# A change to a kernel

A Trainium2 kernel in raw Bass. Each change is traced through the code before it is run; then its result is given, and at the end why.

## The inputs

From the reference program:

~~~python
kernel_name = 'mk_macaron_d2_jaxref_r8_3ea459'
~~~

The reference program's inputs, by name, type and shape:

~~~text
L0_attn_hidden_states: float32 [4, 512, 256]
L0_attn_Wq: float32 [256, 256]
L0_attn_Wk: float32 [256, 256]
L0_attn_Wv: float32 [256, 256]
L0_attn_Wo: float32 [256, 256]
L0_ffn_wq_gate: int32 [704, 256]
L0_ffn_s_gate: float32 [704]
L0_ffn_wq_up: int32 [704, 256]
L0_ffn_s_up: float32 [704]
L0_ffn_wq_down: int32 [256, 704]
L0_ffn_s_down: float32 [256]
L1_attn_Wq: float32 [256, 256]
L1_attn_Wkv: float32 [256, 128]
L1_attn_Wo: float32 [256, 256]
L1_attn_bo: float32 [256]
L1_ffn_w1: float32 [704, 256]
L1_ffn_w2: float32 [704, 256]
L1_ffn_w3: float32 [256, 704]
~~~

## The kernel

This version passes the check below. Parts that the changes do not touch are left out, as marked.

~~~python
import concourse.bass as bass
from concourse import mybir
from contextlib import ExitStack
F32 = mybir.dt.float32
F16 = mybir.dt.float16
BF16 = mybir.dt.bfloat16
I32 = mybir.dt.int32
ACT = mybir.ActivationFunctionType
ALU = mybir.AluOpType
AX = mybir.AxisListType
P = 128
NB = 4
T = 512
NT = 4
D = 256
HID = 704
NH = 16
FC = 6
XS = 16.0
HS = 16.0
WS = 64.0
CS = 16.0
QROWS = 97
class Queue:
    def __init__(self, name, sem):
        self.name, self.sem, self.count, self.items, self.seen = name, sem, 0, [], {}
    def wait(self, tokens):
        for t in tokens:
# ... lines 29 to 34 left out
            if self.seen.get(id(sem), 0) < value:
                self.seen[id(sem)] = value
                self.items.append(lambda e, s=sem, v=value: e.wait_ge(s, v))
    def do(self, fn, *after, inc=True):
        self.wait(after)
        if not inc:
            self.items.append(fn)
            return None
        self.count += 1
        self.items.append(lambda e, f=fn: f(e).then_inc(self.sem, 1))
        return (self.sem, self.count)
    def dma(self, out, in_, group, *after):
        self.wait(after)
        group.count += 16
        self.items.append(lambda e, s=group.sem: e.dma_start(out, in_).then_inc(s, 16))
    def replay(self, e):
        for f in self.items:
            f(e)
class Group:
    def __init__(self, sem):
        self.sem, self.count = sem, 0
    @property
    def done(self):
        return (self.sem, self.count)
class Ring:
    def __init__(self, bufs):
        self.bufs = bufs
        self.idle = [(i, []) for i in range(len(bufs))]
    def take(self):
        i, after = self.idle.pop(0)
# ... lines 65 to 78 stand in the diff
    with ctx:
        def sb(name, shape, dt=F32):
            return ctx.enter_context(nc.sbuf_tensor(name, shape, dt))
        def sem(name):
            return ctx.enter_context(nc.semaphore(name))
        X = sb("X", [P, NB * NT, D])
        WGU = [sb(f"WGU{l}", [P, 2, 2 * HID], F16) for l in range(2)]
        WD = [sb(f"WD{l}", [P, FC, D], F16) for l in range(2)]
        SGU = sb("SGU", [P, 2, FC])
        SGH = sb("SGH", [P, FC])
        SUH = sb("SUH", [P, FC])
        SD = sb("SD", [P, D])
        NQKV = [768, 384]
        WA = [sb(f"WA{l}", [P, 2, 2, NQKV[l]], F16) for l in range(2)]
        WO = [sb(f"WO{l}", [P, 2, 4, D], F16) for l in range(2)]
        ROPE = sb("ROPE", [P, 2, T])
        MASK = sb("MASK", [P, 2, P], BF16)
        ID = sb("ID", [P, P])
        IDH = sb("IDH", [P, P], BF16)
        ONE = sb("ONE", [P, P])
        LN = [[sb(f"XN{i}", [P, NT, D]), sb(f"ST{i}", [P, NT, 6]), sb(f"MV{i}", [P, NT, 2]),
               sb(f"VE{i}", [P, NT]), sb(f"YR{i}", [P, NT]), sb(f"AR{i}", [P, NT])] for i in range(2)]
# ... lines 101 to 110 stand in the diff
        MX = sb("MX", [P, 4, 4, NT])
        NM = sb("NM", [16, 4, P], F16)
        PB = [sb(f"PB{i}", [P, 2, 5 * T]) for i in range(2)]
# ... lines 114 to 123 stand in the diff
        STB = Ring(banks[5:7])
        PVB = Ring(banks[7:8])
        pe = Queue("pe", sem("s_pe"))
        ve = Queue("ve", sem("s_ve"))
        ac = Queue("ac", sem("s_ac"))
        po = Queue("po", sem("s_po"))
        sp = Queue("sp", None)
        stores = []
        def group(name):
            return Group(sem(name))
        g_const = group("g_const")
        sp.dma(X[:, 0:NT, :], x_in[:, 0:NT, :], g_const)
        sp.dma(ID[:, :], ident, g_const)
        g_w0 = group("g_w0")
        raw = [PB[l][:, :, :].rearrange("p a n -> p (a n)") for l in range(2)]
        rawi = raw[0][:, 0:4 * HID + FC * D].bitcast(I32)
        rgu = raw[1][:, 0:4 * HID].rearrange("p (k n) -> p k n", k=2)
        rd = raw[1][:, 4 * HID:4 * HID + FC * D].rearrange("p (c n) -> p c n", c=FC)
        rgui = rawi[:, 0:4 * HID].rearrange("p (k n) -> p k n", k=2)
        rdi = rawi[:, 4 * HID:].rearrange("p (c n) -> p c n", c=FC)
        sp.dma(rgui, gu0, g_w0)
        sp.dma(rdi, wd0, g_w0)
        sp.dma(SGU[:, :, :], sgu0, g_w0)
        sp.dma(SD[:, :], sd0, g_w0)
        g_x = group("g_x")
        sp.dma(X[:, NT:, :], x_in[:, NT:, :], g_x)
        g_a0 = group("g_a0")
# ... lines 151 to 157 stand in the diff
        sp.dma(ROPE[:, :, :], rope, g_c2)
        sp.dma(MASK[:, :, :], mask, g_c2)
        sp.dma(IDH[:, :], identh, g_c2)
        z_sq = po.do(lambda e: e.memset(SQ[:, :, :], 0.0))
        z_sk = po.do(lambda e: e.memset(SK[:, :, :], 0.0))
        z_k1 = po.do(lambda e: e.memset(SK[96:97, :, :], 1.0), z_sk)
        z_v = po.do(lambda e: e.memset(V[:, :, :, 16:32], 1.0), z_k1)
        z_one = po.do(lambda e: e.memset(ONE[:, :], 1.0))
        w_gu0 = ve.do(lambda e: e.tensor_scalar(WGU[0][:, :, :], rgui, -128.0, None, ALU.add), g_w0.done)
        w_d0 = ve.do(lambda e: e.tensor_scalar(WD[0][:, :, :], rdi, -128.0, None, ALU.add))
        w_sg = ve.do(lambda e: e.tensor_scalar(SGH[:, :], SGU[:, 0, :], 0.5 / XS, None, ALU.mult))
        w_su = ve.do(lambda e: e.scalar_tensor_tensor(SUH[:, :], SGU[:, 0, :], 0.5 * HS / (XS * XS),
                                                      SGU[:, 1, :], ALU.mult, ALU.mult))
        w_ffn = [[w_gu0, w_d0, w_sg, w_su], None]
        def attention_weights(l, loaded):
            n = NQKV[l]
            hi = ac.do(lambda e: e.activation(WA[l][:, 0, :, :], ra[l], ACT.Copy, scale=WS), loaded)
            lo = ve.do(lambda e: e.scalar_tensor_tensor(WA[l][:, 1, :, :], ra[l], WS, WA[l][:, 0, :, :],
# ... lines 176 to 180 left out
        w_att = [None, None]
        zeroed = []
        def ternary_weights():
# ... lines 184 to 198 left out
            i, bank, after = DENSE.take()
# ... lines 200 to 205 left out
            last, got = None, []
            for k in range(2):
                u = []
                for i in range(2):
                    u.append(ve.do(lambda e, k=k, i=i: e.tensor_scalar(
                        TB[:, i * HID:(i + 1) * HID], rgu[:, k, i * HID:(i + 1) * HID],
                        GS[:, 3 + i:4 + i], None, ALU.is_lt), t6, last))
                for i in range(2):
                    last = ve.do(lambda e, k=k, i=i: e.scalar_tensor_tensor(
                        WGU[1][:, k, i * HID:(i + 1) * HID], rgu[:, k, i * HID:(i + 1) * HID], GS[:, i:i + 1],
                        TB[:, i * HID:(i + 1) * HID], ALU.is_gt, ALU.subtract), u)
                got.append(last)
                yield 300
            for k in range(2):
                src = rd[:, 3 * k:3 * k + 3, :].rearrange("p c n -> p (c n)")
                u = ve.do(lambda e, s=src: e.tensor_scalar(TB[:, 0:768], s, GS[:, 5:6], None, ALU.is_lt), last)
                last = ve.do(lambda e, s=src, k=k: e.scalar_tensor_tensor(
                    WD[1][:, 3 * k:3 * k + 3, :].rearrange("p c n -> p (c n)"), s, GS[:, 2:3], TB[:, 0:768],
                    ALU.is_gt, ALU.subtract), u)
                got.append(last)
            w_ffn[1] = got
            yield 300
# ... lines 228 to 238 stand in the diff
            y = ve.do(lambda e: e.tensor_scalar(YR[:, :].bitcast(I32), AR[:, :].bitcast(I32), -1.0, 1597463007.0,
                                                ALU.mult, ALU.add), s)
            for _ in range(3):
# ... lines 242 to 250 stand in the diff
                i, bank, after = DENSE.take()
                for t in range(NT):
                    tr = pe.do(lambda e, k=k, t=t, bank=bank: e.transpose(
                        bank[:, t * P:(t + 1) * P], XN[:, t, k * P:(k + 1) * P], ID[:, :]),
                        xn[t], g_const.done, after, inc=t == NT - 1)
                trs.append(tr)
                hi = ac.do(lambda e, k=k, bank=bank: e.activation(xt[0][:, k, :], bank[:, :], ACT.Copy), tr, after_xt)
                lo = ve.do(lambda e, k=k, bank=bank: e.tensor_tensor(xt[1][:, k, :], bank[:, :], xt[0][:, k, :],
                                                                    ALU.subtract), hi, after_xt)
                DENSE.free(i, hi, lo)
                parts += [hi, lo]
                yield 440
# ... lines 263 to 272 stand in the diff
                w = T // 2 if half else T
                got = []
                for u in range(2):
                    i, bank, after = DENSE.take()
                    for j in range(2):
                        for k in range(2):
                            col = u * HID + c * P
                            first, last = j == 0 and k == 0, j == 1 and k == 1
                            if half:
                                for z in range(2):
                                    m = pe.do(lambda e, z=z, j=j, k=k, col=col, bank=bank, first=first, last=last:
                                              e.matmul(bank[64 * z:64 * z + 64, 0:256], WGU[l][:, k, col:col + 64],
                                                       xt[j][:, k, 256 * z:256 * z + 256], start=first, stop=last),
                                              x_parts, w_ffn[l], after, inc=last and z == 1)
                            else:
                                m = pe.do(lambda e, j=j, k=k, col=col, bank=bank, first=first, last=last:
                                          e.matmul(bank[:, :], WGU[l][:, k, col:col + P], xt[j][:, k, :],
# ... lines 290 to 293 left out
                r, _, after_h = H2.take()
                if l == 0:
                    th = ac.do(lambda e, c=c, r=r, bg=bg, w=w: e.activation(TH[:, r, 0:w], bg[:, 0:w], ACT.Tanh,
                                                                            scale=SGH[:, c:c + 1]), mg, after_h)
                    t1 = ve.do(lambda e, r=r, bg=bg, w=w: e.scalar_tensor_tensor(
                        TH[:, r, 0:w], TH[:, r, 0:w], 1.0, bg[:, 0:w], ALU.add, ALU.mult), th, mg, after_h)
                    h = ve.do(lambda e, c=c, r=r, bu=bu, w=w: e.scalar_tensor_tensor(
                        TH[:, r, 0:w], bu[:, 0:w], SUH[:, c:c + 1], TH[:, r, 0:w], ALU.mult, ALU.mult), mu, t1)
                    DENSE.free(ig, th, t1)
                else:
                    th = ac.do(lambda e, r=r, bg=bg, w=w: e.activation(TH[:, r, 0:w], bg[:, 0:w], ACT.Tanh,
                                                                       scale=0.5 / XS), mg, after_h)
                    h = ve.do(lambda e, r=r, bu=bu, w=w: e.scalar_tensor_tensor(
                        TH[:, r, 0:w], TH[:, r, 0:w], 1.0, bu[:, 0:w], ALU.add, ALU.mult), th, mu, after_h)
                    DENSE.free(ig, th)
                DENSE.free(iu, h)
                hi = ac.do(lambda e, c=c, r=r, w=w: e.activation(HH[0][:, c, 0:w], TH[:, r, 0:w], ACT.Copy),
                           h, ffn_free["HH"])
                lo = po.do(lambda e, c=c, r=r, w=w: e.tensor_tensor(HH[1][:, c, 0:w], TH[:, r, 0:w],
                                                                   HH[0][:, c, 0:w], ALU.subtract), hi, h)
                H2.free(r, lo, hi)
# ... lines 315 to 321 stand in the diff
                for q in range(2):
                    t = 2 * pair + q
                    z = t // 2
                    steps = [(c, j) for c in range(FC) for j in range(2)]
                    for s, (c, j) in enumerate(steps):
                        if c < FC - 1:
                            lhs, rhs = HH[j][:, c, t * P:(t + 1) * P], WD[l][:, c, :]
                        else:
                            lhs = HH[j][64 * z:64 * z + 64, c, (t % 2) * P:(t % 2 + 1) * P]
                            rhs = WD[l][64 * z:64 * z + 64, c, :]
                        m = pe.do(lambda e, lhs=lhs, rhs=rhs, bank=bank, q=q, s=s:
                                  e.matmul(bank[:, q * D:(q + 1) * D], lhs, rhs, start=s == 0, stop=s == 11),
# ... lines 334 to 347 stand in the diff
                    DENSE.free(i, y)
                new.append(y)
                yield 2700
# ... lines 351 to 379 stand in the diff
                               m, after_q)
                    DENSE.free(i, qf)
                    sh = ve.do(lambda e, r=r: e.stream_shuffle(QS[:, r, :], QF[:, r, :], [v ^ 8 for v in range(32)]),
                               qf, after_q)
                    s2 = po.do(lambda e, r=r: e.tensor_tensor(QS[:, r, :], QS[:, r, :], ROPE[:, 1, :], ALU.mult),
                               sh, g_c2.done)
# ... lines 386 to 567 stand in the diff
                           g_si.done, outs)
                hi = ac.do(lambda e, g=g: e.activation(CH[0][:, g, :], OT[:, g, :], ACT.Copy, scale=CS), cc, free["CH"])
# ... lines 570 to 578 stand in the diff
                for q in range(2):
                    t = 2 * pair + q
                    steps = [(g, jc, jw) for jc, jw in TERMS for g in range(4)]
                    for s, (g, jc, jw) in enumerate(steps):
                        m = pe.do(lambda e, g=g, jc=jc, jw=jw, t=t, q=q, s=s, bank=bank: e.matmul(
                            bank[:, q * D:(q + 1) * D], CH[jc][:, g, t * P:(t + 1) * P], WO[l][:, jw, g, :],
# ... lines 585 to 633 stand in the diff
        def _(e):
            sp.replay(e)
        @block.tensor
        def _(e):
            pe.replay(e)
        @block.vector
        def _(e):
            ve.replay(e)
        @block.scalar
        def _(e):
            ac.replay(e)
        @block.gpsimd
        def _(e):
            po.replay(e)
def kernel(**inputs):
    import numpy as np
    import concourse.bacc as bacc
    from concourse.bass_utils import run_bass_kernel_spmd
# ... lines 652 to 687 left out
        for _ in range(3):
# ... lines 689 to 694 left out
    alibi_q = np.ascontiguousarray(np.stack(sl + sq, 0))
    kk = np.broadcast_to(np.arange(T).astype(np.float16), (4, T))
    alibi_k = np.ascontiguousarray(np.stack([kk] * 3 + [np.ones((4, T), np.float16)] * 3, 0))
# ... lines 698 to 721 left out
    scratch = nc.dram_tensor("scratch", (2, P, 64), F32, kind="Internal").ap()
# ... lines 723 to 727 left out
~~~

## The check

Each version is built for the chip and then run in the instruction-level simulator with its race detector on. The run must end, and the outputs must be finite and agree with the reference within bounds. A version can fail by a data race, a semaphore race, a deadlock, NaN or inf, wrong values, a read of memory that it has not written, or a refusal by the build. The simulator fills memory that was never written with NaN and refuses most reads of bytes that still belong to an earlier tile.

## Change 1, to the kernel above

~~~diff
--- before.py
+++ after.py
@@ -65,14 +65,36 @@
         return i, self.bufs[i], after
     def free(self, i, *tokens):
         self.idle.append((i, list(tokens)))
-def interleave(*streams):
-    live = [[0.0, w, g] for w, g in streams]
+def interleave(streams):
+    clock = {n: 0.0 for n in streams}
+    share = {n: w for n, (w, _) in streams.items()}
+    live = {n: g for n, (_, g) in streams.items()}
+    blocked = set()
+    now, idle = 0.0, 0
     while live:
-        s = min(live, key=lambda r: r[0] / r[1])
+        ready = [n for n in live if n not in blocked]
+        if not ready:
+            idle += 1
+            assert idle < 4, "every stream waits for another"
+            blocked.clear()
+            continue
+        n = min(ready, key=lambda m: clock[m])
+        now = max(now, clock[n])
         try:
-            s[0] += next(s[2])
+            cost = next(live[n])
         except StopIteration:
-            live.remove(s)
+            del live[n]
+            blocked.clear()
+            continue
+        if cost is None:
+            blocked.add(n)
+            clock[n] = now
+            continue
+        idle = 0
+        for m in blocked:
+            clock[m] = max(clock[m], now)
+        blocked.clear()
+        clock[n] = max(clock[n], now - 3000.0) + (cost / share[n] if cost > 0 else -cost)
 def macaron_kernel(nc, x_in, wqkv0, wo0, gu0, sgu0, wd0, sd0, wqkv1, wo1, gu1, wd1,
                    rope, mask, ident, identh, alibi_q, alibi_k, scratch, out):
     ctx = ExitStack()
@@ -101,10 +123,10 @@
         XT = [[sb(f"XT{i}{j}", [P, 2, T], F16) for j in range(2)] for i in range(2)]
         TH = sb("TH", [P, 2, T])
         HH = [sb(f"HH{j}", [P, FC, T], F16) for j in range(2)]
-        DT = sb("DT", [P, 2, T])
         QF = sb("QF", [P, 2, T])
         QS = sb("QS", [P, 2, T])
-        QP = [sb(f"QP{j}", [P, 4, T], F16) for j in range(2)]
+        QPB = sb("QPB", [P, 2, 2, T], F16)
+        CH = [sb(f"CH{j}", [P, 4, T], F16) for j in range(2)]
         SQ = sb("SQ", [QROWS, NH, T], F16)
         SK = sb("SK", [QROWS, NH, T], F16)
         V = sb("V", [P, NT, NH, 32])
@@ -114,10 +136,9 @@
         OT = sb("OT", [P, 4, T])
         DC = sb("DC", [P, 64])
         RB = sb("RB", [P, 4, T])
-        CH = QP
         GA = sb("GA", [P, 3, 22])
         GS = sb("GS", [P, 6])
-        TB = QP[1][:, :, :].rearrange("p c t -> p (c t)")
+        TB = CH[1][:, :, :].rearrange("p c t -> p (c t)")
         banks = [ctx.enter_context(nc.psum_tensor(f"B{i}", [P, T], F32)) for i in range(8)]
         DENSE = Ring(banks[0:3])
         MAXB = Ring(banks[3:5])
@@ -151,7 +172,7 @@
         ra = [OT[:, 0:3, :].rearrange("p g t -> p (g t)").rearrange("p (k n) -> p k n", k=2),
               raw[0][:, 4 * HID + FC * D:].rearrange("p (k n) -> p k n", k=2)]
         ro = [RB[:, 0:2, :].rearrange("p g t -> p (g t)").rearrange("p (c n) -> p c n", c=4),
-              QP[0][:, :, :].rearrange("p c t -> p (c t)").bitcast(F32).rearrange("p (c n) -> p c n", c=4)]
+              CH[0][:, :, :].rearrange("p c t -> p (c t)").bitcast(F32).rearrange("p (c n) -> p c n", c=4)]
         sp.dma(ra[0], wqkv0, g_a0)
         sp.dma(ro[0], wo0, g_a0)
         g_c2 = group("g_c2")
@@ -228,11 +249,19 @@
         XTR = Ring(XT)
         x_ready = [[g_const.done]] + [[g_const.done, g_x.done] for _ in range(3)]
         LNR = Ring(LN)
-        def layer_norm(b, lag):
+        def layer_norm(b, lag, fine=False):
             slot, (XN, ST6, MV, VE, YR, AR), after_ln = LNR.take()
             st = [ve.do(lambda e, i=i: e.bn_stats(ST6[:, i, :], X[:, NT * b + i, :]), x_ready[b], after_ln)
                   for i in range(NT)]
             mv = [ve.do(lambda e, i=i: e.bn_aggr(MV[:, i, :], ST6[:, i, :]), st[i]) for i in range(NT)]
+            if fine:
+                p1 = ve.do(lambda e: e.tensor_reduce(
+                    XN[:, 0, 0:64], X[:, NT * b:NT * b + NT, :].rearrange("p t (a c) -> p (t a) c", c=16),
+                    AX.X, ALU.add), x_ready[b], after_ln)
+                p2 = ve.do(lambda e: e.tensor_reduce(
+                    XN[:, 1, 0:NT], XN[:, 0, 0:64].rearrange("p (t a) -> p t a", t=NT), AX.X, ALU.add), p1, after_ln)
+                mv.append(ve.do(lambda e: e.tensor_scalar(MV[:, :, 0], XN[:, 1, 0:NT], 1.0 / D, None, ALU.mult),
+                                p2, mv))
             q = ve.do(lambda e: e.tensor_scalar(VE[:, :], MV[:, :, 1], 1e-5, 1.0 / (XS * XS), ALU.add, ALU.mult), mv)
             s = ve.do(lambda e: e.tensor_scalar(AR[:, :].bitcast(I32), VE[:, :].bitcast(I32), 1, None,
                                                 ALU.logical_shift_right), q)
@@ -242,9 +271,9 @@
                 a = ve.do(lambda e: e.scalar_tensor_tensor(AR[:, :], YR[:, :], -0.5, YR[:, :], ALU.mult, ALU.mult), y)
                 a = ve.do(lambda e: e.tensor_tensor(AR[:, :], AR[:, :], VE[:, :], ALU.mult), a)
                 y = ve.do(lambda e: e.scalar_tensor_tensor(YR[:, :], AR[:, :], 1.5, YR[:, :], ALU.add, ALU.mult), a)
-            xn = [po.do(lambda e, i=i: e.tensor_scalar(XN[:, i, :], X[:, NT * b + i, :], MV[:, i, 0:1], YR[:, i:i + 1],
+            xn = [ve.do(lambda e, i=i: e.tensor_scalar(XN[:, i, :], X[:, NT * b + i, :], MV[:, i, 0:1], YR[:, i:i + 1],
                                                        ALU.subtract, ALU.mult), y) for i in range(NT)]
-            yield lag
+            yield -lag
             n, xt, after_xt = XTR.take()
             parts, trs = [], []
             for k in range(2):
@@ -263,10 +292,9 @@
             LNR.free(slot, trs, xn[-1])
             return n, xt, parts, xn
         H2 = Ring([0, 1])
-        D2 = Ring([0, 1])
         ffn_free = {"HH": []}
         def ffn(b, l):
-            n, xt, x_parts, x_read = yield from layer_norm(b, 2500)
+            n, xt, x_parts, x_read = yield from layer_norm(b, 4000, l == 0)
             ready = []
             for c in range(FC):
                 half = c == FC - 1
@@ -315,7 +343,7 @@
                 ready += [hi, lo]
                 yield 870 if half else 1740
             XTR.free(n, mu)
-            yield 1500
+            yield -3500
             new = []
             for pair in range(2):
                 i, bank, after = DENSE.take()
@@ -334,14 +362,14 @@
                                   ready, w_ffn[l], after, inc=s == 11)
                 xv = X[:, NT * b + 2 * pair:NT * b + 2 * pair + 2, :].rearrange("p t n -> p (t n)")
                 if l == 0:
-                    r, _, after_d = D2.take()
+                    r, _, after_d = H2.take()
                     sdb = SD[:, :].unsqueeze(1).to_broadcast([P, 2, D])
                     d = ve.do(lambda e, r=r, bank=bank, sdb=sdb: e.scalar_tensor_tensor(
-                        DT[:, r, :].rearrange("p (t n) -> p t n", t=2), bank[:, :].rearrange("p (t n) -> p t n", t=2),
+                        TH[:, r, :].rearrange("p (t n) -> p t n", t=2), bank[:, :].rearrange("p (t n) -> p t n", t=2),
                         0.5 / HS, sdb, ALU.mult, ALU.mult), m, after_d)
                     DENSE.free(i, d)
-                    y = po.do(lambda e, r=r, xv=xv: e.tensor_tensor(xv, xv, DT[:, r, :], ALU.add), d, x_read)
-                    D2.free(r, y)
+                    y = po.do(lambda e, r=r, xv=xv: e.tensor_tensor(xv, xv, TH[:, r, :], ALU.add), d, x_read)
+                    H2.free(r, y)
                 else:
                     y = ve.do(lambda e, xv=xv, bank=bank: e.scalar_tensor_tensor(
                         xv, bank[:, :], 0.25 / XS, xv, ALU.mult, ALU.add), m, x_read)
@@ -351,29 +379,33 @@
             ffn_free["HH"] = [m]
             x_ready[b] = new
         Q2 = Ring([0, 1])
+        QPR = Ring([0, 1])
         PR = Ring(PB)
-        free = {k: [] for k in ("QP", "SQ", "SQM", "SK", "V", "MX", "NM", "OT", "DC", "RB", "CH", "SCR")}
-        consts = {"alibi": None}
         TERMS = [(0, 0), (0, 1), (1, 0)]
-        def attention(b, l):
-            KH = NH if l == 0 else 4
-            n, xt, x_parts, x_read = yield from layer_norm(b, 2500)
-            inv = 1.0 / (XS * WS)
-            g_st = group(f"g_st{l}{b}")
-            def project(cols, width, w):
+        inv = 1.0 / (XS * WS)
+        ATT = [(b, l) for l in range(2) for b in range(NB)]
+        fronts, valued, cores, tails, quads_done = set(), set(), set(), set(), set()
+        att = [{} for _ in ATT]
+        free = {"SQ": [[] for _ in range(4)], "SK": [[] for _ in range(4)], "V": [], "MX": [[]] * 4, "NM": [[]] * 4,
+                "OT": [[]] * 4, "DC": [], "RB": [], "CH": [], "SCR": [[], []]}
+        def khead(l, h):
+            return h if l == 0 else h % 4
+        def front(n):
+            b, l = ATT[n]
+            slot, xt, x_parts, x_read = yield from layer_norm(b, 4000)
+            groups = [group(f"g_st{n}{i}") for i in range(2)]
+            order = (0, 2, 1, 3) if l == 0 else (2, 0, 1)
+            for c in order:
+                width = 64 if (l == 1 and c == 2) else P
                 i, bank, after = DENSE.take()
                 for s, (jw, jx) in enumerate(TERMS):
                     for k in range(2):
-                        m = pe.do(lambda e, jw=jw, jx=jx, k=k, s=s: e.matmul(
-                            bank[0:width, :], WA[l][:, jw, k, cols:cols + width], xt[jx][:, k, :],
+                        m = pe.do(lambda e, c=c, jw=jw, jx=jx, k=k, s=s, width=width, bank=bank: e.matmul(
+                            bank[0:width, :], WA[l][:, jw, k, c * P:c * P + width], xt[jx][:, k, :],
                             start=s == 0 and k == 0, stop=s == 2 and k == 1),
-                            x_parts, w, after, inc=s == 2 and k == 1)
-                return i, bank, m
-            nq = 4 if l == 0 else 3
-            parts = []
-            for c in range(nq):
-                width = 64 if (l == 1 and c == 2) else P
-                i, bank, m = project(c * P, width, w_att[l])
+                            x_parts, w_att[l], after, inc=s == 2 and k == 1)
+                rq, _, after_p = QPR.take()
+                QP = [QPB[:, rq, j, :] for j in range(2)]
                 if l == 0:
                     r, _, after_q = Q2.take()
                     qf = ac.do(lambda e, r=r, bank=bank: e.activation(QF[:, r, :], bank[:, :], ACT.Copy, scale=inv),
@@ -386,182 +418,199 @@
                     c2 = ve.do(lambda e, r=r: e.tensor_tensor(QF[:, r, :], QF[:, r, :], ROPE[:, 0, :], ALU.mult),
                                sh, g_c2.done)
                     ad = ve.do(lambda e, r=r: e.tensor_tensor(QF[:, r, :], QF[:, r, :], QS[:, r, :], ALU.add), s2, c2)
-                    hi = ac.do(lambda e, c=c, r=r: e.activation(QP[0][:, c, :], QF[:, r, :], ACT.Copy),
-                               ad, free["QP"])
-                    lo = po.do(lambda e, c=c, r=r: e.tensor_tensor(QP[1][:, c, :], QF[:, r, :], QP[0][:, c, :],
-                                                                  ALU.subtract), hi, free["QP"])
+                    hi = ac.do(lambda e, r=r, QP=QP: e.activation(QP[0], QF[:, r, :], ACT.Copy), ad, after_p)
+                    lo = po.do(lambda e, r=r, QP=QP: e.tensor_tensor(QP[1], QF[:, r, :], QP[0], ALU.subtract),
+                               hi, after_p)
                     Q2.free(r, hi, lo)
                 else:
-                    hi = ac.do(lambda e, c=c, w=width, bank=bank: e.activation(
-                        QP[0][0:w, c, :], bank[0:w, :], ACT.Copy, scale=inv), m, free["QP"])
-                    lo = ve.do(lambda e, c=c, w=width, bank=bank: e.scalar_tensor_tensor(
-                        QP[1][0:w, c, :], bank[0:w, :], inv, QP[0][0:w, c, :], ALU.mult, ALU.subtract),
-                        hi, free["QP"])
+                    hi = ac.do(lambda e, width=width, bank=bank, QP=QP: e.activation(
+                        QP[0][0:width], bank[0:width, :], ACT.Copy, scale=inv), m, after_p)
+                    lo = ve.do(lambda e, width=width, bank=bank, QP=QP: e.scalar_tensor_tensor(
+                        QP[1][0:width], bank[0:width, :], inv, QP[0][0:width], ALU.mult, ALU.subtract),
+                        hi, after_p)
                     DENSE.free(i, hi, lo)
+                yield 1300
                 is_q = c < 2
-                blocks = ((0, 0), (1, 1), (2, 0)) if is_q else ((0, 0), (1, 0), (2, 1))
-                heads = (8 * c if is_q else (8 * (c - 2) if l == 0 else 0), 4 if width == 64 else 8)
-                for blk, j in blocks:
-                    dst = (SQ if is_q else SK)[16 * blk:16 * blk + 16, heads[0]:heads[0] + heads[1], :]
-                    sp.dma(dst, QP[j][0:width, c, :], g_st, (hi, lo)[j], free["SQ" if is_q else "SK"],
-                           z_sq, z_k1)
-                yield 1300
-            stacked = g_st.done
-            free["QP"] = [stacked]
+                h0 = 8 * (c % 2) if (is_q or l == 0) else 0
+                nh = 4 if width == 64 else 8
+                need = (n - 1, 3) if (not is_q and l == 1) else (n - 1, (h0 + nh) // 4 - 1)
+                while n and need not in quads_done:
+                    yield None
+                g = groups[h0 // 8]
+                was = free["SQ" if is_q else "SK"]
+                before = [was[q] for q in range(4)] if (not is_q and l == 1) else [was[h0 // 4], was[(h0 + nh - 1) // 4]]
+                for blk, j in (((0, 0), (1, 1), (2, 0)) if is_q else ((0, 0), (1, 0), (2, 1))):
+                    dst = (SQ if is_q else SK)[16 * blk:16 * blk + 16, h0:h0 + nh, :]
+                    sp.dma(dst, QP[j][0:width], g, (hi, lo)[j], before, z_sq, z_k1)
+                QPR.free(rq, g.done)
+            if n == NB:
+                while (n - 1, 3) not in quads_done:
+                    yield None
+                g = group("g_ali")
+                sp.dma(SQ[48:54, :, :], alibi_q, g, free["SQ"])
+                sp.dma(SK[48:54, 0:4, :], alibi_k, g, free["SK"])
+                consts.append(g.done)
+            att[n].update(slot=slot, xt=xt, stacked=[g.done for g in groups], x_read=x_read, x_parts=x_parts)
+            fronts.add(n)
+        def values(n):
+            b, l = ATT[n]
+            xt = att[n]["xt"]
+            KH = NH if l == 0 else 4
             v0 = 2 * D if l == 0 else 320
             vw = 16 * KH
-            per = T // vw if vw < T else 1
-            per = min(per, NT)
-            v_ready = []
+            per = min(T // vw, NT)
+            got = []
             for t0 in range(0, NT, per):
                 i, bank, after = DENSE.take()
                 for t in range(t0, t0 + per):
                     for s, (jw, jx) in enumerate(TERMS):
                         for k in range(2):
-                            m = pe.do(lambda e, t0=t0, jw=jw, jx=jx, k=k, s=s, t=t, bank=bank: e.matmul(
+                            m = pe.do(lambda e, jw=jw, jx=jx, k=k, s=s, t=t, t0=t0, bank=bank: e.matmul(
                                 bank[:, (t - t0) * vw:(t - t0 + 1) * vw], xt[jx][:, k, t * P:(t + 1) * P],
                                 WA[l][:, jw, k, v0:v0 + vw],
                                 start=s == 0 and k == 0, stop=s == 2 and k == 1),
-                                after, inc=s == 2 and k == 1)
-                vv = ac.do(lambda e, per=per, t0=t0, bank=bank: e.activation(
+                                att[n]["x_parts"], w_att[l], after, inc=s == 2 and k == 1)
+                vv = ac.do(lambda e, t0=t0, bank=bank: e.activation(
                     V[:, t0:t0 + per, 0:KH, 0:16],
                     bank[:, 0:per * vw].rearrange("p (t h d) -> p t h d", t=per, h=KH), ACT.Copy, scale=inv),
-                    m, free["V"])
+                    m, free["V"], z_v)
                 DENSE.free(i, vv)
-                v_ready.append(vv)
+                got.append(vv)
                 yield 1300
-            XTR.free(n, m)
-            def khead(h):
-                return h if l == 0 else h % 4
-            maxed = {}
-            def max_pass(g):
-                got = []
-                for t in range(NT):
-                    per = [4, 2, 1, 1][t]
-                    kw = (t + 1) * P
-                    for h0 in range(0, 4, per):
-                        i, bank, after = MAXB.take()
-                        for a in range(per):
-                            h = 4 * g + h0 + a
-                            pe.do(lambda e, a=a, h=h, t=t, kw=kw, bank=bank: e.matmul(
-                                bank[:, a * kw:(a + 1) * kw], SQ[0:96, h, t * P:(t + 1) * P],
-                                SK[0:96, khead(h), 0:kw], start=a == 0, stop=False, skip_group_check=True),
-                                stacked, consts["alibi"] if l else None, z_k1, after, inc=False)
-                        for a in range(per):
-                            m = pe.do(lambda e, a=a, t=t, kw=kw, bank=bank: e.matmul(
-                                bank[:, a * kw + t * P:(a + 1) * kw], IDH[:, :], MASK[:, 0, :],
-                                start=False, stop=True, skip_group_check=True), g_c2.done, inc=a == per - 1)
-                        r = ve.do(lambda e, g=g, h0=h0, t=t, per=per, kw=kw, bank=bank: e.tensor_reduce(
-                            MX[:, g, h0:h0 + per, t], bank[:, 0:per * kw].rearrange("p (a k) -> p a k", a=per),
-                            AX.X, ALU.max, negate=True), m, free["MX"])
-                        MAXB.free(i, r)
-                        got.append(r)
-                        yield 330
-                i, bank, after = MAXB.take()
-                tr = pe.do(lambda e, bank=bank: e.transpose(bank[0:16, 0:P], MX[:, g, :, :].rearrange("p h t -> p (h t)"),
-                                                 ID[:, :]), got, after)
-                nm = ac.do(lambda e, bank=bank: e.activation(NM[:, g, :], bank[0:16, 0:P], ACT.Copy), tr, free["NM"])
-                MAXB.free(i, nm)
-                gr = group(f"g_nm{l}{b}{g}")
-                sp.dma(SQ[96:97, 4 * g:4 * g + 4, :].rearrange("o h (t q) -> o (h t) q", t=NT), NM[:, g, :], gr,
-                       nm, free["SQM"], z_sq)
-                maxed[g] = (gr.done, tr)
-            LAYOUT = [(0, 0), (0, 1), (0, 2), (1, 0), (1, 1)]
-            exps = {}
-            def place(a, kb):
-                return [(0, 0), (T, 0), (2 * T, 0), (T + 384, 0)][kb][0] + (
-                    0 if a == 0 else (3 * T if kb != 2 else 256))
-            def st_pass(g):
-                slot, pbuf, after_p = PR.take()
-                got = []
-                for pr in range(2):
-                    h = 4 * g + 2 * pr
-                    todo = [[(0, 0)], [(0, 1), (0, 3)], [(0, 2), (1, 2)], [(1, 0)], [(1, 1), (1, 3)]]
-                    for s, items in enumerate(todo):
-                        i, bank, after = STB.take()
-                        at = 0
-                        cols = []
-                        for a, kb in items:
-                            w = T - kb * P
-                            pe.do(lambda e, a=a, kb=kb, w=w, at=at, bank=bank, h=h: e.matmul(
-                                bank[:, at:at + w], SK[0:QROWS, khead(h + a), kb * P:(kb + 1) * P],
-                                SQ[0:QROWS, h + a, kb * P:T], start=at == 0, stop=False, skip_group_check=True),
-                                maxed[g][0], after, inc=False)
-                            assert place(a, kb) == s * T + at
-                            cols.append(at)
-                            at += w
-                        for at in cols:
-                            m = pe.do(lambda e, at=at, bank=bank: e.matmul(
-                                bank[:, at:at + P], IDH[:, :], MASK[:, 1, :], start=False, stop=True,
-                                skip_group_check=True), inc=at == cols[-1])
-                        ex = ac.do(lambda e, pr=pr, s=s, bank=bank, pbuf=pbuf: e.activation(
-                            pbuf[:, pr, s * T:(s + 1) * T], bank[:, :], ACT.Exp, scale=0.25), m, after_p)
-                        STB.free(i, ex)
-                        got.append(ex)
-                        yield 330
-                exps[g] = (slot, pbuf, got, m)
-            outs = []
-            def pv_pass(g):
-                slot, pbuf, got, _ = exps[g]
-                i, bank, after = PVB.take()
-                for kb in range(NT):
-                    for a in range(4):
-                        at = place(a % 2, kb)
+            XTR.free(att[n]["slot"], m)
+            att[n]["v"] = got
+            valued.add(n)
+        def max_pass(n, g):
+            b, l = ATT[n]
+            got = []
+            stacked = [att[n]["stacked"][g // 2 if l == 0 else x] for x in ((0,) if l == 0 else (0, g // 2))]
+            for t in range(NT):
+                per = [4, 2, 1, 1][t]
+                kw = (t + 1) * P
+                for h0 in range(0, 4, per):
+                    i, bank, after = MAXB.take()
+                    for a in range(per):
+                        h = 4 * g + h0 + a
+                        pe.do(lambda e, a=a, h=h, t=t, kw=kw, bank=bank: e.matmul(
+                            bank[:, a * kw:(a + 1) * kw], SQ[0:96, h, t * P:(t + 1) * P],
+                            SK[0:96, khead(l, h), 0:kw], start=a == 0, stop=False, skip_group_check=True),
+                            stacked, consts, z_k1, after, inc=False)
+                    for a in range(per):
+                        m = pe.do(lambda e, a=a, t=t, kw=kw, bank=bank: e.matmul(
+                            bank[:, a * kw + t * P:(a + 1) * kw], IDH[:, :], MASK[:, 0, :],
+                            start=False, stop=True, skip_group_check=True), g_c2.done, inc=a == per - 1)
+                    r = ve.do(lambda e, h0=h0, t=t, per=per, kw=kw, bank=bank: e.tensor_reduce(
+                        MX[:, g, h0:h0 + per, t], bank[:, 0:per * kw].rearrange("p (a k) -> p a k", a=per),
+                        AX.X, ALU.max, negate=True), m, free["MX"][g])
+                    MAXB.free(i, r)
+                    got.append(r)
+                    yield 330
+            i, bank, after = MAXB.take()
+            tr = pe.do(lambda e, bank=bank: e.transpose(bank[0:16, 0:P], MX[:, g, :, :].rearrange("p h t -> p (h t)"),
+                                             ID[:, :]), got, after)
+            nm = ac.do(lambda e, bank=bank: e.activation(NM[:, g, :], bank[0:16, 0:P], ACT.Copy), tr, free["NM"][g])
+            MAXB.free(i, nm)
+            gr = group(f"g_nm{n}{g}")
+            sp.dma(SQ[96:97, 4 * g:4 * g + 4, :].rearrange("o h (t q) -> o (h t) q", t=NT), NM[:, g, :], gr,
+                   nm, free["SQ"][g], z_sq)
+            free["MX"][g] = [tr]
+            free["NM"][g] = [gr.done]
+            att[n]["max", g] = gr.done
+        PLACE = {(0, 0): 0, (0, 1): T, (0, 3): T + 384, (0, 2): 2 * T, (1, 2): 2 * T + 256,
+                 (1, 0): 3 * T, (1, 1): 4 * T, (1, 3): 4 * T + 384}
+        def st_pass(n, g):
+            b, l = ATT[n]
+            slot, pbuf, after_p = PR.take()
+            got = []
+            for pr in range(2):
+                h = 4 * g + 2 * pr
+                todo = [[(0, 0)], [(0, 1), (0, 3)], [(0, 2), (1, 2)], [(1, 0)], [(1, 1), (1, 3)]]
+                for s, items in enumerate(todo):
+                    i, bank, after = STB.take()
+                    for a, kb in items:
                         w = T - kb * P
-                        m = pe.do(lambda e, a=a, kb=kb, at=at, w=w: e.matmul(
-                            bank[32 * a:32 * a + 32, kb * P:T], V[:, kb, khead(4 * g + a), :],
-                            pbuf[:, a // 2, at:at + w], start=kb == 0, stop=kb == NT - 1),
-                            got, v_ready, z_v, after, inc=kb == NT - 1 and a == 3)
-                    yield 900 - 200 * kb
-                PR.free(slot, m)
-                o = ac.do(lambda e: e.activation(OT[:, g, :], bank[:, :], ACT.Copy), m, free["OT"])
-                PVB.free(i, o)
-                outs.append(o)
-                return m
-            def both(x, y):
-                a, bb = x, y
-                while True:
-                    done = 0
-                    for s in (a, bb):
-                        try:
-                            yield next(s)
-                        except StopIteration:
-                            done += 1
-                    if done == 2:
-                        return
-            yield from max_pass(0)
-            yield from max_pass(1)
+                        at = PLACE[a, kb] - s * T
+                        pe.do(lambda e, a=a, kb=kb, w=w, at=at, bank=bank, h=h: e.matmul(
+                            bank[:, at:at + w], SK[0:QROWS, khead(l, h + a), kb * P:(kb + 1) * P],
+                            SQ[0:QROWS, h + a, kb * P:T], start=at == 0, stop=False, skip_group_check=True),
+                            att[n]["max", g], after, inc=False)
+                    for a, kb in items:
+                        at = PLACE[a, kb] - s * T
+                        m = pe.do(lambda e, at=at, bank=bank: e.matmul(
+                            bank[:, at:at + P], IDH[:, :], MASK[:, 1, :], start=False, stop=True,
+                            skip_group_check=True), inc=(a, kb) == items[-1])
+                    ex = ac.do(lambda e, pr=pr, s=s, bank=bank, pbuf=pbuf: e.activation(
+                        pbuf[:, pr, s * T:(s + 1) * T], bank[:, :], ACT.Exp, scale=0.25), m, after_p)
+                    STB.free(i, ex)
+                    got.append(ex)
+                    yield 330
+            free["SQ"][g] = [m]
+            free["SK"][g] = [m]
+            quads_done.add((n, g))
+            att[n]["exp", g] = (slot, pbuf, got)
+        def pv_pass(n, g):
+            b, l = ATT[n]
+            slot, pbuf, got = att[n]["exp", g]
+            i, bank, after = PVB.take()
+            for kb in range(NT):
+                for a in range(4):
+                    at = PLACE[a % 2, kb]
+                    w = T - kb * P
+                    m = pe.do(lambda e, a=a, kb=kb, at=at, w=w: e.matmul(
+                        bank[32 * a:32 * a + 32, kb * P:T], V[:, kb, khead(l, 4 * g + a), :],
+                        pbuf[:, a // 2, at:at + w], start=kb == 0, stop=kb == NT - 1),
+                        got, att[n]["v"], z_v, after, inc=kb == NT - 1 and a == 3)
+                yield 900 - 200 * kb
+            PR.free(slot, m)
+            o = ac.do(lambda e: e.activation(OT[:, g, :], bank[:, :], ACT.Copy), m, free["OT"][g])
+            PVB.free(i, o)
+            att[n]["o", g] = o
+            if g == 3:
+                free["V"] = [m]
+        def both(*gens):
+            gens = list(gens)
+            while gens:
+                for s in list(gens):
+                    try:
+                        yield next(s)
+                    except StopIteration:
+                        gens.remove(s)
+        def core(n):
+            while n not in fronts:
+                yield None
+            yield from max_pass(n, 0)
+            yield from both(max_pass(n, 1), values(n))
             for g in range(4):
-                if g + 2 < 4:
-                    yield from both(st_pass(g), max_pass(g + 2))
-                else:
-                    yield from st_pass(g)
-                if g >= 1:
-                    yield from pv_pass(g - 1)
-            last_st = exps[3][3]
-            last_pv = yield from pv_pass(3)
-            free["MX"] = [maxed[g][1] for g in range(4)]
-            free["NM"] = [maxed[g][0] for g in range(4)]
-            free["SQ"] = free["SK"] = free["SQM"] = [last_st]
-            free["V"] = [last_pv]
-            g_dc = group(f"g_dc{l}{b}")
+                if g == 1:
+                    while n and n - 1 not in tails:
+                        yield None
+                yield from both(st_pass(n, g), *([max_pass(n, g + 2)] if g < 2 else []),
+                                *([pv_pass(n, g - 1)] if g else []))
+            yield from pv_pass(n, 3)
+            cores.add(n)
+        def tail(n):
+            b, l = ATT[n]
+            while n not in cores:
+                yield None
+            outs = [att[n]["o", g] for g in range(4)]
+            g_dc = group(f"g_dc{n}")
             for a in range(4):
                 sp.dma(DC[32 * a:32 * a + 32, :],
                        OT[32 * a + 16:32 * a + 17, :, :].rearrange("o g (s t) -> o (g s) t", t=64),
                        g_dc, outs, free["DC"])
             rc = ve.do(lambda e: e.reciprocal(DC[:, :], DC[:, :]), g_dc.done)
-            g_so = group(f"g_so{l}{b}")
-            sp.dma(scratch[b % 2], DC[:, :], g_so, rc, free["SCR"])
+            g_so = group(f"g_so{n}")
+            sp.dma(scratch[n % 2], DC[:, :], g_so, rc, free["SCR"][n % 2])
             stores.append(g_so)
-            g_si = group(f"g_si{l}{b}")
+            g_si = group(f"g_si{n}")
             for a in range(4):
-                src = scratch[b % 2, 32 * a:32 * a + 32, :].rearrange("(o p) t -> o (p t)", o=1)
+                src = scratch[n % 2, 32 * a:32 * a + 32, :].rearrange("(o p) t -> o (p t)", o=1)
                 rows = 17 if l == 1 else 16
                 sp.dma(RB[32 * a:32 * a + rows, :, :].rearrange("p g t -> p (g t)"),
                        src.to_broadcast([rows, 4 * T]), g_si, g_so.done, free["RB"], zeroed)
             free["DC"] = [g_so.done]
-            free["SCR"] = [g_si.done]
-            yield 7000
+            free["SCR"][n % 2] = [g_si.done]
+            yield -9000
             c_ready = []
             for g in range(4):
                 cc = po.do(lambda e, g=g: e.tensor_tensor(OT[:, g, :], OT[:, g, :], RB[:, g, :], ALU.mult),
@@ -570,9 +619,10 @@
                 lo = ve.do(lambda e, g=g: e.scalar_tensor_tensor(CH[1][:, g, :], OT[:, g, :], CS, CH[0][:, g, :],
                                                                 ALU.mult, ALU.subtract), hi, cc, free["CH"])
                 c_ready += [hi, lo]
-                yield 300
+                free["OT"][g] = [hi, lo, g_dc.done]
+                yield -1000
             free["RB"] = [cc]
-            free["OT"] = [hi, lo, g_dc.done]
+            tails.add(n)
             new = []
             for pair in range(2):
                 i, bank, after = DENSE.take()
@@ -585,49 +635,55 @@
                             start=s == 0, stop=s == 11), c_ready, w_att[l], after, inc=s == 11)
                 xv = X[:, NT * b + 2 * pair:NT * b + 2 * pair + 2, :].rearrange("p t n -> p (t n)")
                 y = ve.do(lambda e, xv=xv, bank=bank: e.scalar_tensor_tensor(
-                    xv, bank[:, :], 1.0 / (CS * WS), xv, ALU.mult, ALU.add), m, x_read)
+                    xv, bank[:, :], 1.0 / (CS * WS), xv, ALU.mult, ALU.add), m, att[n]["x_read"])
                 DENSE.free(i, y)
                 new.append(y)
                 yield 2700
-            free["QP"] = [m]
+            free["CH"] = [m]
             x_ready[b] = new
-        def seq(*gens):
-            for g in gens:
-                yield from g
-        def finish(b):
-            g = group(f"g_out{b}")
-            sp.dma(out[:, NT * b:NT * b + NT, :], X[:, NT * b:NT * b + NT, :], g, x_ready[b])
-            stores.append(g)
-            yield 1
-        def prepare_a0():
+            state[b] = ("A", l)
+        consts = []
+        state = {}
+        def fronts_stream():
+            for n, (b, l) in enumerate(ATT):
+                while state.get(b) != ("F", l) or (n and n - 1 not in valued):
+                    yield None
+                yield from front(n)
+        def ffn_stream():
+            def step(b, l, needs, says):
+                while state.get(b) != needs:
+                    yield None
+                yield from ffn(b, l)
+                state[b] = says
+            for b in range(1, NB):
+                yield from step(b, 0, None, ("F", 0))
+            for b in range(NB):
+                yield from step(b, 0, ("A", 0), ("M", 0))
+                yield from step(b, 1, ("M", 0), ("F", 1))
+            for b in range(NB):
+                yield from step(b, 1, ("A", 1), ("E", 1))
+                g = group(f"g_out{b}")
+                sp.dma(out[:, NT * b:NT * b + NT, :], X[:, NT * b:NT * b + NT, :], g, x_ready[b])
+                stores.append(g)
+        def cores_stream():
+            for n in range(len(ATT)):
+                yield from core(n)
+        def tails_stream():
+            for n in range(len(ATT)):
+                yield from tail(n)
+        def prepare():
             w_att[0] = attention_weights(0, g_a0.done)
             zeroed.append(po.do(lambda e: e.memset(RB[:, :, :], 0.0), w_att[0]))
-            yield 1
-        def prepare_l1():
+            yield 500
             yield from ternary_weights()
             g = group("g_a1")
             sp.dma(ra[1], wqkv1, g)
             sp.dma(ro[1], wo1, g)
             w_att[1] = attention_weights(1, g.done)
-            yield 1
-        def begin_l1():
-            g = group("g_ali")
-            sp.dma(SQ[48:54, :, :], alibi_q, g, free["SQ"])
-            sp.dma(SK[48:54, 0:4, :], alibi_k, g, free["SK"])
-            consts["alibi"] = g.done
-            yield 1
-        F, A = 20000.0, 46000.0
-        interleave((F, ffn(0, 0)), (F / 8, seq(prepare_a0(), prepare_l1())))
-        interleave((A, attention(0, 0)), (F, ffn(1, 0)))
-        interleave((A, attention(1, 0)), (3 * F, seq(ffn(2, 0), ffn(0, 0), ffn(0, 1))))
-        interleave((A, attention(2, 0)), (3 * F, seq(ffn(3, 0), ffn(1, 0), ffn(1, 1))))
-        interleave((A, attention(3, 0)), (2 * F, seq(ffn(2, 0), ffn(2, 1))))
-        interleave((1, begin_l1()))
-        interleave((A, attention(0, 1)), (2 * F, seq(ffn(3, 0), ffn(3, 1))))
-        interleave((A, attention(1, 1)), (F, seq(ffn(0, 1), finish(0))))
-        interleave((A, attention(2, 1)), (F, seq(ffn(1, 1), finish(1))))
-        interleave((A, attention(3, 1)), (F, seq(ffn(2, 1), finish(2))))
-        interleave((F, seq(ffn(3, 1), finish(3))))
+        interleave({"ffn": (0.9, ffn(0, 0)), "prepare": (0.1, prepare())})
+        state[0] = ("F", 0)
+        interleave({"core": (0.45, cores_stream()), "front": (0.15, fronts_stream()),
+                    "tail": (0.15, tails_stream()), "ffn": (0.4, ffn_stream())})
         sp.wait([g.done for g in stores])
         block = ctx.enter_context(nc.Block())
         @block.sync
~~~

### Trace

1. The diff, in order.
 - `interleave` becomes a clocked scheduler with blocking (`yield None`).
 - `DT` goes and `QPB` [P,2,2,512] F16 comes. `QP` is replaced by a separate `CH`; `TB` and `ro[1]` move onto `CH`.
 - `layer_norm` gains `fine` (two reductions into `XN`, a mean into `MV`). `xn` moves from `po` to `ve`.
 - `ffn` uses `H2`/`TH` in place of `D2`/`DT`.
 - Attention is split into `front`, `values`, `max_pass`, `st_pass`, `pv_pass`, `core` and `tail`, with per-quad `free` lists, two semaphores per front, and a two-slot ring `QPR`.
 - The driver becomes four streams with `state`, `fronts`, `valued`, `tails` and `quads_done`.

2. Space. `DT` was 2·512·4 = 4096 bytes. `QPB` is 2·2·512·2 = 4096 bytes. Old `QP` and new `CH` are each 2·4096 bytes. The total does not move.

3. `CH` aliases. `ro[1]` needs 4·256·4 = 4096 bytes, which is exactly `CH[0]`. `TB` needs up to 1408 columns, and `CH[1]` has 2048. Both are used in `prepare`, which ends before any tail is emitted. The first `CH` write follows `cc`, which follows `g_si`, then `rc` on `ve`. It also sits behind PE work that waited on `w_att`. This closes.

4. `fine`. `p1` reads X as [P,64,16] and writes `XN[:,0,0:64]`. `p2` waits on `p1` and writes 4 columns. The mean waits on `p2, mv` before overwriting `MV[:,:,0]`. The full `XN` write by `xn` waits on `y`, later on the same counting queue. `after_ln` guards the first write. All operands are SBUF F32 on VectorE. Nothing is left open.

5. `H2` shared. The up part frees a slot with `lo, hi`, and the down part takes it with `after_d` on its first write. `y` on `po` reads it and frees it. Each take is freed before a yield, and only one ffn runs at a time, so the ring cannot run empty.

6. Do other rings run dry, or does the scheduler assert? `XTR` has 2 slots: ffn holds one, and front n starts only when `n - 1 in valued`, after `XTR.free`. `LNR` likewise has two users. `PR` has 2 slots: st(g) and pv(g-1) hold both, and st(g+1) begins after pv(g-1) has freed. `PVB` is held by one pv at a time. For stream progress, front(1) needs (0,1) and then (0,3), which core 0 supplies without waiting for tails. Core 1 at g = 1 waits for tail 0, which needs only core 0. Ffn waits for ("A",0), given by tail 0. No cycle appears.

7. `SQ`/`SK` reuse. Front n at c=0 requires (n-1,1) and waits on `was[0]` and `was[1]`, the last PE matmuls of st for those quads. They come after the max passes over the same heads in PE order. At l=1, K goes to heads 0:4, read by all quads, and `before` takes all four. Row 96 is rewritten after `free["SQ"][g]`. This holds, as does the alibi load, which waits on all quads.

8. `OT`, `V`. pv(n,0) is emitted only once n-1 is in `tails`, so `free["OT"][0]` already holds tail n-1's readers. `values(n)` runs after pv(n-1,3), so `free["V"]` is current. Both close.

9. The front semaphores, l = 0, order (0, 2, 1, 3). `g = groups[h0 // 8]`: c=0 has h0 = 0, group 0; c=2 has h0 = 8·(2%2) = 0, group 0; c=1 and c=3 have h0 = 8, group 1. Each c issues three DMAs and `dma` adds 16 for each. Group 0 counts 48 after c=0 and 96 after c=2. The max pass waits on 96, the full count, which is sound.

10. Is every other wait on these groups for the full count? `QPR.free(rq, g.done)` reads the count at that moment.
 - c=0: slot 0, freed with (group 0, 48).
 - c=2: slot 1, freed with (group 0, 96).
 - c=1: takes slot 0, so `after_p` = (group 0, 48). `hi` on `ac` and `lo` on `po` wait for 48 before overwriting `QPB[:,0]`.
 - c=3: takes slot 1 with 96, the full count.
 So 48 is an intermediate value.

11. Can c=2's DMAs raise the semaphore before c=0's have finished? They wait for c=2's own `hi`/`lo`, for `before`, and for `z_sq, z_k1`. Those `hi`/`lo` wait on the PE result and on slot 1's tokens, never on c=0's DMAs. In front 0 slot 1 has no tokens at all. Being behind c=0's DMAs on `sp` does not put all of c=0's increments ahead of c=2's: the Trainium skill's DMA page says completion is not FIFO per issuing engine, and that two in-flight DMAs sharing one semaphore can fill each other's count.

12. Does anything on `ac` or `po` keep the wait for 48 ahead of c=2's DMA issue? c=1's `hi` is emitted after c=2's `hi` on the same queue. In program order c=2's copies are done by then, so `sp` is free to have all six DMAs in flight when the wait on 48 is evaluated. Parts of c=0's 48 can be missing while c=2's increments supply them. The wait can be met by different sets of increments, and slot 0 could be overwritten while c=0's DMAs still read it.

13. Does a later wait mask it? The core's first wait on group 0 is on PE, for 96, and is emitted after the front. `ac` has no earlier wait on that semaphore, so `seen` does not suppress the 48. The case recurs in fronts 1 to 3, and at l=1: c=2 takes slot 0 (48), c=0 takes slot 1 (96), c=1 takes slot 0 on 48.

14. Compare the groups whose code is printed: `g_const`, `g_w0`, `g_dc`, `g_si` and the old `g_st` are waited at their final counts. The old `free["QP"]` used `stacked`, the full count. The intermediate wait is new.

15. Weighing. Space, rings, the stream order and the per-quad reuse close. The partial wait of 48 on a semaphore with 96 in flight is present in the first front, whatever the timing. The data overlap on `QPB` slot 0 is its consequence, possible only on some timings. The forecast is that the race detector reports a semaphore race at the c=1 reuse of `QPB` slot 0.

Verdict before the run: it fails with a semaphore race (chance of passing: 10 in 100).

### Result

The version failed with a semaphore race.

~~~text
SemaphoreRace: Activation (I-9669) waits for semaphore $111 g_st00 >= 48, which can be met by SP (I-71) (incremented it to 16), SP (I-73) (incremented it to 32), SP (I-74) (incremented it to 48) and also by SP (I-76) (incremented it to 64), SP (I-77) (incremented it to 80), SP (I-79) (incremented it to 96): on hardware the wait may pass after either.
~~~

## Trying a fix

Steps 9 to 12 found this fault. The first three SP DMAs in the message are those of c=0 and the last three those of c=2, all on g_st00. The Activation wait for 48 is the reuse of QPB slot 0 by c=1. Each chunk needs its own semaphore, in both layers.

~~~diff
--- before.py
+++ after.py
@@ -394,5 +394,5 @@
             b, l = ATT[n]
             slot, xt, x_parts, x_read = yield from layer_norm(b, 4000)
-            groups = [group(f"g_st{n}{i}") for i in range(2)]
+            stacked = [[], []]
             order = (0, 2, 1, 3) if l == 0 else (2, 0, 1)
             for c in order:
@@ -437,5 +437,5 @@
                 while n and need not in quads_done:
                     yield None
-                g = groups[h0 // 8]
+                g = group(f"g_st{n}{c}")
                 was = free["SQ" if is_q else "SK"]
                 before = [was[q] for q in range(4)] if (not is_q and l == 1) else [was[h0 // 4], was[(h0 + nh - 1) // 4]]
@@ -444,4 +444,5 @@
                     sp.dma(dst, QP[j][0:width], g, (hi, lo)[j], before, z_sq, z_k1)
                 QPR.free(rq, g.done)
+                stacked[h0 // 8].append(g.done)
             if n == NB:
                 while (n - 1, 3) not in quads_done:
@@ -451,5 +452,5 @@
                 sp.dma(SK[48:54, 0:4, :], alibi_k, g, free["SK"])
                 consts.append(g.done)
-            att[n].update(slot=slot, xt=xt, stacked=[g.done for g in groups], x_read=x_read, x_parts=x_parts)
+            att[n].update(slot=slot, xt=xt, stacked=stacked, x_read=x_read, x_parts=x_parts)
             fronts.add(n)
         def values(n):
~~~

Every chunk semaphore now ends at 48, so both the slot reuse and the max pass wait for full counts. The max pass still covers the same chunks through nested token lists, a form that before already uses. Semaphores for the fronts rise from 16 to 28, which likely fits in 256, the count on the core, of which some are reserved. The main risk is a second fault in the large change that the first race hid. Chance of passing: 77 in 100.

The patched version passed the check.

The run confirms one semaphore per chunk for the slot reuse and the max pass. It is a cure that keeps the two-slot ring and gives up 12 semaphores; the patched version was not run on a chip. "Each chunk needs its own semaphore" is too strong: one for each `QPB` slot would also do, since a slot's next DMAs follow the wait for its earlier ones. The passing build bears out "likely fits in 256".

## Why change 1 failed

The rule is in the Trainium skill's DMA page: with two DMAs in flight on one semaphore, a wait for the earlier count can pass before the earlier DMA has landed. By that page a chip is exposed too: `hi` could overwrite slot 0 while chunk 0's DMAs still read it. That overlap is not run.

Before the change `QP` had a block of its own for each chunk, so no chunk reused another's bytes within an attention block.

The trace in hindsight. The forecast was right. Steps 10 to 12 decided it, and the message confirms both counts.

Step 3 is weak: "behind PE work that waited on `w_att`". The first `CH` write is in `tail(0)`, layer 0, where PE waits on `w_att[0]`; `ro[1]` belongs to `w_att[1]`, whose lines are partly left out. The `rc` order on `ve` that the step also names does not depend on this.

Step 13: "at l=1: c=2 takes slot 0" holds only for fronts 4 and 6. Three takes per front leave slot 1 next, so fronts 5 and 7 start with slot 1; the 48 wait recurs there all the same.

The patched version keeps the space, ring and stream code, so its pass settles those doubts for the simulator's check.

To carry over. When a change frees ring slots with a DMA group's running count, check whether each later DMA on the same semaphore is ordered after that wait, or after the increments that the count covers. If it is ordered after neither, the wait does not identify the earlier DMAs.
